# A change to a kernel

A Trainium2 kernel in raw Bass. Each change is traced through the code before it is run; then its result is given, and at the end why.

## The reference

~~~python
import numpy as np
import jax
import jax.numpy as jnp
def _softmax(x, axis=-1):
    return jax.nn.softmax(x, axis=axis)
def _gelu(x):
    return jax.nn.gelu(x, approximate=True)
def _silu(x):
    return jax.nn.silu(x)
def _sigmoid(x):
    return jax.nn.sigmoid(x)
def _layernorm(x, axis=-1, eps=1e-05):
    m = jnp.mean(x, axis=axis, keepdims=True)
    v = jnp.var(x, axis=axis, keepdims=True)
    return (x - m) / jnp.sqrt(v + eps)
def _scatter_add(tgt, idx, src, axis=0):
    return tgt.at[idx].add(src)
def _segment_sum(src, seg, n):
    return jax.ops.segment_sum(src, seg, n)
kernel_name = 'mk_adj_resnorm_d1_adj_r2_907d80'
def setup_inputs(seed: int=0):
    np.random.seed(seed)
    _w = jnp.asarray
    def _rec_inputs():
        import jax
        import jax.numpy as jnp
        _gk = jax.random.key(seed)
        x = -0.000929 + 1 * jax.random.normal(jax.random.fold_in(_gk, 1), (8192, 64), jnp.float32)
        _w = (1.0 + jnp.arange(8192, dtype=jnp.float32)) ** (-0.5)
        _w = _w / _w.mean()
        _pij = jnp.clip(0.000244141 * _w[:, None] * _w[None, :], 0.0, 1.0)
        _a = jax.random.uniform(jax.random.fold_in(_gk, 2), (8192, 8192)) < _pij
        _a = jnp.logical_or(_a, jnp.eye(8192, dtype=bool))
        _af = _a.astype(jnp.float32)
        _af = _af * jax.random.uniform(jax.random.fold_in(_gk, 3), (8192, 8192), jnp.float32, 0.05, 1)
        adj = _af
        return (x, adj)
    x, adj = _rec_inputs()
    def _L0_gnn_setup():
        import jax, jax.numpy as jnp
        import numpy as np
        P_DROP = 0.1
        key = jax.random.key(seed)
        k1, k2, k3 = jax.random.split(key, 3)
        N, D = (8192, 64)
        x = jax.random.normal(k1, (N, D), dtype=jnp.float32)
        adj = jax.random.uniform(k2, (N, N), dtype=jnp.float32)
        u = jax.random.uniform(k3, (N, D), dtype=jnp.float32)
        return {'x': x, 'adj': adj, 'u': u}
    _L0_gnn_all = _L0_gnn_setup()
    _L0_gnn_in = {k: v for k, v in _L0_gnn_all.items() if k in ('u',)}
    del _L0_gnn_all
    return {'x': x, 'adj': adj, 'L0_gnn_u': _L0_gnn_in['u']}
def reference(x, adj, L0_gnn_u):
    import jax
    import jax.numpy as jnp
    def _L0_gnn_ref(x, adj, u):
        import jax, jax.numpy as jnp
        import numpy as np
        P_DROP = 0.1
        keep = (u >= P_DROP).astype(x.dtype)
        x_drop = x * keep / (1.0 - P_DROP)
        return jnp.matmul(adj, x_drop)
    x = _layernorm(x + _L0_gnn_ref(x, adj, L0_gnn_u), axis=-1)
    return x
_drawn_inputs = setup_inputs
def setup_inputs(seed=0):
    import zlib
    import numpy as np
    out = dict(_drawn_inputs(seed))
    spreads = {}
    factors = {}
    for name, (base, spread) in spreads.items():
        noise = np.random.default_rng([zlib.crc32(name.encode()), seed]).standard_normal(out[name].shape)
        drawn = base * np.exp(spread * noise) if base else spread * noise
        out[name] = jnp.asarray(drawn.astype(out[name].dtype))
    for name, factor in factors.items():
        out[name] = (out[name] * factor).astype(out[name].dtype)
    return out
~~~

## The kernel

This version passes the check below.

~~~python
import concourse.bass as bass
from concourse import mybir
from contextlib import ExitStack
N = 8192
D = 64
P = 128
NB = N // P
COLS = 512
CHUNKS = N // COLS
J = COLS // P
SLOTS = 16
PB = NB // SLOTS
NARROW = 2
LAST_J = J // NARROW
LAST_COLS = LAST_J * P
LAST_PB = PB * COLS // LAST_COLS
LAST_SLOTS = NB // LAST_PB
TAIL_PARTS = (4, 4)
FINAL = CHUNKS - 2 + NARROW
XQ = 4
XB = NB // XQ
P_DROP = 0.1
EPS = 1e-5
def graph_layernorm(nc, x, adj, adj_last, u, out):
    fp32 = mybir.dt.float32
    ALU = mybir.AluOpType
    ACT = mybir.ActivationFunctionType
    AX_X = mybir.AxisListType.X
    ctx = ExitStack()
    with ctx:
        def sb(name, shape):
            return ctx.enter_context(nc.sbuf_tensor(name, shape, fp32))
        def pb(name, shape):
            return ctx.enter_context(nc.psum_tensor(name, shape, fp32))
        def sem(name):
            return ctx.enter_context(nc.semaphore(name))
        pieces = [sb(f"piece{s}", [P, PB, COLS]) for s in range(SLOTS)]
        x_sb = sb("x_sb", [P, NB, D])
        u_sb = sb("u_sb", [P, NB, D])
        xdrop = sb("xdrop", [P, NB, D])
        node_sum = sb("node_sum", [P, 2, NB])
        fold = sb("fold", [P, D])
        eps = sb("eps", [P, 1])
        sums_T = sb("sums_T", [P, 2, COLS])
        y = sb("y", [P, 2, J, D])
        squares = sb("squares", [P, J, D])
        square_sum = sb("square_sum", [P, J])
        std = sb("std", [P, J])
        rstd = sb("rstd", [P, J])
        rows = sb("rows", [P, 2, J, D])
        acc = [pb(f"acc{i}", [P, COLS]) for i in range(2)]
        folded = [pb(f"folded{i}", [P, J, D]) for i in range(2)]
        last_parts = [(sum(TAIL_PARTS[:n]), TAIL_PARTS[n]) for n in range(len(TAIL_PARTS))]
        narrow = [piece[:, :, :].rearrange("p b i -> p (b i)").rearrange("p (b i) -> p b i", i=LAST_COLS)
                  for piece in pieces]
        part_in = [sem(f"part_in{n}") for n in range(len(TAIL_PARTS))]
        piece_in = [sem(f"piece_in{s}") for s in range(SLOTS)]
        x_in = [sem(f"x_in{q}") for q in range(XQ)]
        piece_used = sem("piece_used")
        sums_copied = sem("sums_copied")
        folded_ready = sem("folded_ready")
        y_ready = sem("y_ready")
        dropped = sem("dropped")
        fold_zero = sem("fold_zero")
        fold_half = sem("fold_half")
        fold_ready = sem("fold_ready")
        eps_ready = sem("eps_ready")
        masked = sem("masked")
        node_sum_ready = sem("node_sum_ready")
        x_centred = sem("x_centred")
        squares_ready = sem("squares_ready")
        var_ready = sem("var_ready")
        std_ready = sem("std_ready")
        rstd_ready = sem("rstd_ready")
        rows_ready = sem("rows_ready")
        stored = [sem(f"stored{i}") for i in range(2)]
        block = ctx.enter_context(nc.Block())
        @block.sync
        def _(sp):
            def load(c, s):
                sp.dma_start(pieces[s][:, :, :], adj[c * SLOTS + s, :, :, :]).then_inc(piece_in[s], 16)
            for s in range(SLOTS):
                load(0, s)
            with sp.Fori(1, CHUNKS - 1) as c:
                for s in range(SLOTS):
                    sp.wait_ge(piece_used, c * SLOTS + (s + 1 - SLOTS))
                    load(c, s)
            for s in range(SLOTS):
                sp.wait_ge(piece_used, (CHUNKS - 2) * SLOTS + s + 1)
                if s < SLOTS - 1:
                    sp.dma_start(narrow[s], adj_last[s, :, :, :]).then_inc(piece_in[s], 16)
                else:
                    for n, (b, size) in enumerate(last_parts):
                        sp.dma_start(narrow[s][:, b:b + size, :],
                                     adj_last[s, :, b:b + size, :]).then_inc(part_in[n], 16)
        @block.gpsimd
        def _(pool):
            nc.gpsimd.memset(eps[:, :], EPS).then_inc(eps_ready, 1)
            nc.gpsimd.memset(fold[:, :], 0.0).then_inc(fold_zero, 1)
            pool.wait_ge(fold_zero, 1)
            nc.gpsimd.affine_select(out=fold[:, :], in_=fold[:, :], compare_op=ALU.not_equal, fill=1.0, base=0,
                                    pattern=[[-1, D]], channel_multiplier=1).then_inc(fold_half, 1)
            pool.wait_ge(fold_half, 1)
            nc.gpsimd.affine_select(out=fold[:, :], in_=fold[:, :], compare_op=ALU.not_equal, fill=1.0, base=-D,
                                    pattern=[[-1, D]], channel_multiplier=1).then_inc(fold_ready, 1)
        @block.tensor
        def _(pe):
            def products(i, piece, k0, blocks, cols):
                for b in range(blocks):
                    k = k0 + b
                    h = b % 2
                    last = nc.tensor.matmul(acc[i][D * h:D * h + D, 0:cols], xdrop[:, k, :], piece[:, b, :],
                                            start=(k < 2), stop=(k >= NB - 2))
                last.then_inc(piece_used, 1)
            def multiply(c, i, s):
                pe.wait_ge(piece_in[s], c * 16 + 16)
                products(i, pieces[s], s * PB, PB, COLS)
            def fold_rows(c, i, nj=J):
                pe.wait_ge(sums_copied, c + 1)
                for j in range(nj):
                    last = nc.tensor.matmul(folded[i][:, j, :], sums_T[:, i, j * P:j * P + P], fold[:, :],
                                            start=True, stop=True)
                last.then_inc(folded_ready, 1)
            def wide(c, i):
                multiply(c, i, 0)
                fold_rows(c - 1, 1 - i)
                for s in range(1, SLOTS):
                    multiply(c, i, s)
            for s in range(SLOTS):
                if s % (SLOTS // XQ) == 0:
                    pe.wait_ge(dropped, s // (SLOTS // XQ) + 1)
                multiply(0, 0, s)
            pe.wait_ge(fold_ready, 1)
            wide(1, 1)
            with pe.Fori(1, (CHUNKS - 2) // 2) as t:
                for i in range(2):
                    c = t * 2 + i
                    pe.wait_ge(sums_copied, c - 1)
                    wide(c, i)
            pe.wait_ge(sums_copied, CHUNKS - 3)
            wide(CHUNKS - 2, 0)
            for m in range(NARROW):
                c = CHUNKS - 1 + m
                i = c % 2
                pe.wait_ge(sums_copied, c - 1)
                for n in range(LAST_SLOTS):
                    s = m * LAST_SLOTS + n
                    if s < SLOTS - 1:
                        pe.wait_ge(piece_in[s], 16 * CHUNKS)
                        products(i, narrow[s], n * LAST_PB, LAST_PB, LAST_COLS)
                    else:
                        for part, (b, size) in enumerate(last_parts):
                            pe.wait_ge(part_in[part], 16)
                            products(i, narrow[s][:, b:b + size, :], n * LAST_PB + b, size, LAST_COLS)
                    if n == 0:
                        fold_rows(c - 1, 1 - i, nj=LAST_J if m else J)
            fold_rows(FINAL, FINAL % 2, nj=LAST_J)
        @block.scalar
        def _(act):
            for q in range(XQ):
                for dst, src in ((x_sb, x), (u_sb, u)):
                    act.dma_start(dst[:, q * XB:q * XB + XB, :], src[:, q * XB:q * XB + XB, :]).then_inc(x_in[q], 16)
            act.wait_ge(eps_ready, 1)
            def step(c, i, used, block0, again=True, nj=J):
                act.wait_ge(piece_used, used)
                if again:
                    act.wait_ge(folded_ready, c - 1)
                nc.scalar.copy(sums_T[:, i, 0:nj * P], acc[i][:, 0:nj * P]).then_inc(sums_copied, 1)
                act.wait_ge(var_ready, c + 1)
                nc.scalar.activation(std[:, 0:nj], square_sum[:, 0:nj], ACT.Sqrt, bias=eps[:, :],
                                     scale=1.0 / D).then_inc(std_ready, 1)
                act.wait_ge(rows_ready, c + 1)
                act.dma_start(out[:, bass.ds(block0, nj), :], rows[:, i, 0:nj, :]).then_inc(stored[i], 16)
            def wide(c, i, again=True):
                step(c, i, c * SLOTS + SLOTS, c * J, again)
            wide(0, 0, again=False)
            wide(1, 1, again=False)
            with act.Fori(1, (CHUNKS - 2) // 2) as t:
                for i in range(2):
                    wide(t * 2 + i, i)
            wide(CHUNKS - 2, 0)
            for m in range(NARROW):
                c = CHUNKS - 1 + m
                used = (CHUNKS - 1) * SLOTS + (m + 1) * LAST_SLOTS
                if c == FINAL:
                    used += len(TAIL_PARTS) - 1
                step(c, c % 2, used, NB - J + m * LAST_J, nj=LAST_J)
            for i in range(2):
                act.wait_ge(stored[i], 16 * ((FINAL + 2 - i) // 2))
        @block.vector
        def _(dve):
            def quarter(q):
                return slice(q * XB, q * XB + XB)
            def centre(out, in_, q, which, ready):
                n = which * XQ + q + 1
                nc.vector.reduce_sum(node_sum[:, which, quarter(q)], in_[:, quarter(q), :],
                                     AX_X).then_inc(node_sum_ready, 1)
                dve.wait_ge(node_sum_ready, n)
                sums = node_sum[:, which, quarter(q)].unsqueeze(2).to_broadcast([P, XB, D])
                nc.vector.scalar_tensor_tensor(out=out[:, quarter(q), :], in0=sums, scalar=-1.0 / D,
                                               in1=in_[:, quarter(q), :], op0=ALU.mult,
                                               op1=ALU.add).then_inc(ready, 1)
            for q in range(XQ):
                dve.wait_ge(x_in[q], 32)
                nc.vector.scalar_tensor_tensor(out=u_sb[:, quarter(q), :], in0=u_sb[:, quarter(q), :], scalar=P_DROP,
                                               in1=x_sb[:, quarter(q), :], op0=ALU.is_ge,
                                               op1=ALU.mult).then_inc(masked, 1)
                dve.wait_ge(masked, q + 1)
                centre(xdrop, u_sb, q, 0, dropped)
            for q in range(XQ):
                centre(x_sb, x_sb, q, 1, x_centred)
            dve.wait_ge(x_centred, XQ)
            def normalise(c, i, block0, stores=None, nj=J):
                def per_row(v):
                    return v[:, 0:nj].unsqueeze(2).to_broadcast([P, nj, D])
                dve.wait_ge(folded_ready, c + 1)
                nc.vector.scalar_tensor_tensor(out=y[:, i, 0:nj, :], in0=folded[i][:, 0:nj, :],
                                               scalar=1.0 / (1.0 - P_DROP), in1=x_sb[:, bass.ds(block0, nj), :],
                                               op0=ALU.mult, op1=ALU.add).then_inc(y_ready, 1)
                dve.wait_ge(y_ready, c + 1)
                nc.vector.tensor_tensor(squares[:, 0:nj, :], y[:, i, 0:nj, :], y[:, i, 0:nj, :],
                                        ALU.mult).then_inc(squares_ready, 1)
                dve.wait_ge(squares_ready, c + 1)
                nc.vector.reduce_sum(square_sum[:, 0:nj], squares[:, 0:nj, :], AX_X).then_inc(var_ready, 1)
                dve.wait_ge(std_ready, c + 1)
                nc.vector.reciprocal(rstd[:, 0:nj], std[:, 0:nj]).then_inc(rstd_ready, 1)
                if stores is not None:
                    dve.wait_ge(stored[i], stores)
                dve.wait_ge(rstd_ready, c + 1)
                nc.vector.tensor_tensor(rows[:, i, 0:nj, :], y[:, i, 0:nj, :], per_row(rstd),
                                        ALU.mult).then_inc(rows_ready, 1)
                dve.wait_ge(rows_ready, c + 1)
            normalise(0, 0, 0)
            normalise(1, 1, J)
            with dve.Fori(1, (CHUNKS - 2) // 2) as t:
                for i in range(2):
                    c = t * 2 + i
                    normalise(c, i, c * J, stores=t * 16)
            normalise(CHUNKS - 2, 0, (CHUNKS - 2) * J, stores=16 * ((CHUNKS - 2) // 2))
            for m in range(NARROW):
                c = CHUNKS - 1 + m
                normalise(c, c % 2, NB - J + m * LAST_J, stores=16 * (c // 2), nj=LAST_J)
def kernel(x, adj, L0_gnn_u):
    import numpy as np
    import concourse.bacc as bacc
    from concourse.bass_utils import run_bass_kernel_spmd
    nc = bacc.Bacc("TRN2", target_bir_lowering=False, num_devices=1)
    fp32 = mybir.dt.float32
    a = np.asarray(adj).reshape(P, CHUNKS, J, P, SLOTS, PB)[:, :CHUNKS - 1].transpose(1, 4, 3, 5, 2, 0)
    z = np.asarray(adj).reshape(P, CHUNKS, NARROW, LAST_J, P, LAST_SLOTS, LAST_PB)[:, -1].transpose(1, 4, 3, 5, 2, 0)
    arrays = {
        "x": np.ascontiguousarray(x).reshape(P, NB, D),
        "adj": np.ascontiguousarray(a).reshape((CHUNKS - 1) * SLOTS, P, PB, COLS),
        "adj_last": np.ascontiguousarray(z).reshape(SLOTS, P, LAST_PB, LAST_COLS),
        "u": np.ascontiguousarray(L0_gnn_u).reshape(P, NB, D),
    }
    args = [nc.dram_tensor(n, v.shape, fp32, kind="ExternalInput").ap() for n, v in arrays.items()]
    out = nc.dram_tensor("out", (P, NB, D), fp32, kind="ExternalOutput").ap()
    graph_layernorm(nc, *args, out)
    r = run_bass_kernel_spmd(nc, [arrays], core_ids=[0])
    return r.results[0]["out"].reshape(N, D)
~~~

## The check

Each version is built for the chip and then run in the instruction-level simulator with its race detector on. The run must end, and the outputs must be finite and agree with the reference within bounds. A version can fail by a data race, a semaphore race, a deadlock, NaN or inf, wrong values, a read of memory that it has not written, or a refusal by the build. The simulator fills memory that was never written with NaN and refuses most reads of bytes that still belong to an earlier tile.

## Change 1, to the kernel above

~~~diff
--- before.py
+++ after.py
@@ -8,19 +8,19 @@
 COLS = 512
 CHUNKS = N // COLS
 J = COLS // P
-SLOTS = 16
+SLOTS = 4
 PB = NB // SLOTS
 NARROW = 2
 LAST_J = J // NARROW
 LAST_COLS = LAST_J * P
 LAST_PB = PB * COLS // LAST_COLS
 LAST_SLOTS = NB // LAST_PB
-TAIL_PARTS = (4, 4)
 FINAL = CHUNKS - 2 + NARROW
-XQ = 4
-XB = NB // XQ
+GROUP = 4
 P_DROP = 0.1
+KEEP = 1.0 - P_DROP
 EPS = 1e-5
+PARTS = ((26, 6), (15, 17), (14, 11, 7), (2, 8, 6, 5, 4, 3, 2, 2))
 def graph_layernorm(nc, x, adj, adj_last, u, out):
     fp32 = mybir.dt.float32
     ALU = mybir.AluOpType
@@ -36,47 +36,61 @@
             return ctx.enter_context(nc.semaphore(name))
         pieces = [sb(f"piece{s}", [P, PB, COLS]) for s in range(SLOTS)]
         x_sb = sb("x_sb", [P, NB, D])
-        u_sb = sb("u_sb", [P, NB, D])
         xdrop = sb("xdrop", [P, NB, D])
+        rows = sb("rows", [P, NB, D])
         node_sum = sb("node_sum", [P, 2, NB])
         fold = sb("fold", [P, D])
+        lift = sb("lift", [P, P])
         eps = sb("eps", [P, 1])
+        eps_lifted = sb("eps_lifted", [P, 1])
         sums_T = sb("sums_T", [P, 2, COLS])
-        y = sb("y", [P, 2, J, D])
+        y = sb("y", [P, J, D])
         squares = sb("squares", [P, J, D])
         square_sum = sb("square_sum", [P, J])
+        stats = sb("stats", [P, 6])
+        moments = sb("moments", [P, LAST_J, 2])
         std = sb("std", [P, J])
         rstd = sb("rstd", [P, J])
-        rows = sb("rows", [P, 2, J, D])
         acc = [pb(f"acc{i}", [P, COLS]) for i in range(2)]
         folded = [pb(f"folded{i}", [P, J, D]) for i in range(2)]
-        last_parts = [(sum(TAIL_PARTS[:n]), TAIL_PARTS[n]) for n in range(len(TAIL_PARTS))]
+        lifted = pb("lifted", [P, LAST_J, COLS])
         narrow = [piece[:, :, :].rearrange("p b i -> p (b i)").rearrange("p (b i) -> p b i", i=LAST_COLS)
                   for piece in pieces]
-        part_in = [sem(f"part_in{n}") for n in range(len(TAIL_PARTS))]
+        parts = [(s, sum(sizes[:n]), size) for s, sizes in enumerate(PARTS) for n, size in enumerate(sizes)]
         piece_in = [sem(f"piece_in{s}") for s in range(SLOTS)]
-        x_in = [sem(f"x_in{q}") for q in range(XQ)]
+        part_in = [sem(f"part_in{n}") for n in range(len(parts))]
+        x_in = sem("x_in")
+        u_in = sem("u_in")
         piece_used = sem("piece_used")
+        narrow_done = sem("narrow_done")
         sums_copied = sem("sums_copied")
+        half_copied = sem("half_copied")
         folded_ready = sem("folded_ready")
         y_ready = sem("y_ready")
         dropped = sem("dropped")
         fold_zero = sem("fold_zero")
         fold_half = sem("fold_half")
         fold_ready = sem("fold_ready")
+        lift_zero = sem("lift_zero")
+        lift_ready = sem("lift_ready")
         eps_ready = sem("eps_ready")
         masked = sem("masked")
         node_sum_ready = sem("node_sum_ready")
         x_centred = sem("x_centred")
         squares_ready = sem("squares_ready")
         var_ready = sem("var_ready")
+        last_stats = sem("last_stats")
+        last_var0 = sem("last_var0")
+        last_var1 = sem("last_var1")
         std_ready = sem("std_ready")
         rstd_ready = sem("rstd_ready")
         rows_ready = sem("rows_ready")
-        stored = [sem(f"stored{i}") for i in range(2)]
+        stored = sem("stored")
         block = ctx.enter_context(nc.Block())
         @block.sync
         def _(sp):
+            sp.dma_start(x_sb[:, :, :], x[:, :, :]).then_inc(x_in, 16)
+            sp.dma_start(xdrop[:, :, :], u[:, :, :]).then_inc(u_in, 16)
             def load(c, s):
                 sp.dma_start(pieces[s][:, :, :], adj[c * SLOTS + s, :, :, :]).then_inc(piece_in[s], 16)
             for s in range(SLOTS):
@@ -85,17 +99,14 @@
                 for s in range(SLOTS):
                     sp.wait_ge(piece_used, c * SLOTS + (s + 1 - SLOTS))
                     load(c, s)
-            for s in range(SLOTS):
-                sp.wait_ge(piece_used, (CHUNKS - 2) * SLOTS + s + 1)
-                if s < SLOTS - 1:
-                    sp.dma_start(narrow[s], adj_last[s, :, :, :]).then_inc(piece_in[s], 16)
-                else:
-                    for n, (b, size) in enumerate(last_parts):
-                        sp.dma_start(narrow[s][:, b:b + size, :],
-                                     adj_last[s, :, b:b + size, :]).then_inc(part_in[n], 16)
+            for n, (s, b, size) in enumerate(parts):
+                if b == 0:
+                    sp.wait_ge(piece_used, (CHUNKS - 2) * SLOTS + s + 1)
+                sp.dma_start(narrow[s][:, b:b + size, :], adj_last[s, :, b:b + size, :]).then_inc(part_in[n], 16)
         @block.gpsimd
         def _(pool):
             nc.gpsimd.memset(eps[:, :], EPS).then_inc(eps_ready, 1)
+            nc.gpsimd.memset(eps_lifted[:, :], EPS * KEEP * KEEP).then_inc(eps_ready, 1)
             nc.gpsimd.memset(fold[:, :], 0.0).then_inc(fold_zero, 1)
             pool.wait_ge(fold_zero, 1)
             nc.gpsimd.affine_select(out=fold[:, :], in_=fold[:, :], compare_op=ALU.not_equal, fill=1.0, base=0,
@@ -103,18 +114,22 @@
             pool.wait_ge(fold_half, 1)
             nc.gpsimd.affine_select(out=fold[:, :], in_=fold[:, :], compare_op=ALU.not_equal, fill=1.0, base=-D,
                                     pattern=[[-1, D]], channel_multiplier=1).then_inc(fold_ready, 1)
+            nc.gpsimd.memset(lift[:, :], 0.0).then_inc(lift_zero, 1)
+            pool.wait_ge(lift_zero, 1)
+            nc.gpsimd.affine_select(out=lift[:, :], in_=lift[:, :], compare_op=ALU.not_equal, fill=KEEP, base=0,
+                                    pattern=[[-1, P]], channel_multiplier=1).then_inc(lift_ready, 1)
         @block.tensor
         def _(pe):
             def products(i, piece, k0, blocks, cols):
                 for b in range(blocks):
                     k = k0 + b
-                    h = b % 2
+                    h = k % 2
                     last = nc.tensor.matmul(acc[i][D * h:D * h + D, 0:cols], xdrop[:, k, :], piece[:, b, :],
                                             start=(k < 2), stop=(k >= NB - 2))
-                last.then_inc(piece_used, 1)
+                return last
             def multiply(c, i, s):
                 pe.wait_ge(piece_in[s], c * 16 + 16)
-                products(i, pieces[s], s * PB, PB, COLS)
+                products(i, pieces[s], s * PB, PB, COLS).then_inc(piece_used, 1)
             def fold_rows(c, i, nj=J):
                 pe.wait_ge(sums_copied, c + 1)
                 for j in range(nj):
@@ -127,8 +142,7 @@
                 for s in range(1, SLOTS):
                     multiply(c, i, s)
             for s in range(SLOTS):
-                if s % (SLOTS // XQ) == 0:
-                    pe.wait_ge(dropped, s // (SLOTS // XQ) + 1)
+                pe.wait_ge(dropped, s + 1)
                 multiply(0, 0, s)
             pe.wait_ge(fold_ready, 1)
             wide(1, 1)
@@ -143,91 +157,114 @@
                 c = CHUNKS - 1 + m
                 i = c % 2
                 pe.wait_ge(sums_copied, c - 1)
-                for n in range(LAST_SLOTS):
-                    s = m * LAST_SLOTS + n
-                    if s < SLOTS - 1:
-                        pe.wait_ge(piece_in[s], 16 * CHUNKS)
-                        products(i, narrow[s], n * LAST_PB, LAST_PB, LAST_COLS)
-                    else:
-                        for part, (b, size) in enumerate(last_parts):
-                            pe.wait_ge(part_in[part], 16)
-                            products(i, narrow[s][:, b:b + size, :], n * LAST_PB + b, size, LAST_COLS)
-                    if n == 0:
+                for n, (s, b, size) in enumerate(parts):
+                    if s // LAST_SLOTS != m:
+                        continue
+                    k0 = (s % LAST_SLOTS) * LAST_PB + b
+                    pe.wait_ge(part_in[n], 16)
+                    last = products(i, narrow[s][:, b:b + size, :], k0, size, LAST_COLS)
+                    if k0 + size == NB:
+                        last.then_inc(narrow_done, 1)
+                    if k0 == 0:
                         fold_rows(c - 1, 1 - i, nj=LAST_J if m else J)
-            fold_rows(FINAL, FINAL % 2, nj=LAST_J)
+                        if c == FINAL:
+                            pe.wait_ge(lift_ready, 1)
+                            pe.wait_ge(x_centred, SLOTS)
+                            for j in range(LAST_J):
+                                nc.tensor.matmul(lifted[:, j, 0:D], lift[:, :], x_sb[:, NB - LAST_J + j, :],
+                                                 start=True, stop=False)
+            i = FINAL % 2
+            pe.wait_ge(sums_copied, FINAL + 1)
+            nc.tensor.matmul(lifted[:, 0, 0:D], sums_T[:, i, 0:P], fold[:, :],
+                             start=False, stop=True).then_inc(folded_ready, 1)
+            pe.wait_ge(half_copied, 1)
+            nc.tensor.matmul(lifted[:, 1, 0:D], sums_T[:, i, P:2 * P], fold[:, :],
+                             start=False, stop=True).then_inc(folded_ready, 1)
         @block.scalar
         def _(act):
-            for q in range(XQ):
-                for dst, src in ((x_sb, x), (u_sb, u)):
-                    act.dma_start(dst[:, q * XB:q * XB + XB, :], src[:, q * XB:q * XB + XB, :]).then_inc(x_in[q], 16)
-            act.wait_ge(eps_ready, 1)
-            def step(c, i, used, block0, again=True, nj=J):
-                act.wait_ge(piece_used, used)
-                if again:
-                    act.wait_ge(folded_ready, c - 1)
-                nc.scalar.copy(sums_T[:, i, 0:nj * P], acc[i][:, 0:nj * P]).then_inc(sums_copied, 1)
+            act.wait_ge(eps_ready, 2)
+            def spread(c, nj=J):
                 act.wait_ge(var_ready, c + 1)
                 nc.scalar.activation(std[:, 0:nj], square_sum[:, 0:nj], ACT.Sqrt, bias=eps[:, :],
                                      scale=1.0 / D).then_inc(std_ready, 1)
+            def wide(c, i, again=True):
+                act.wait_ge(piece_used, c * SLOTS + SLOTS)
+                if again:
+                    act.wait_ge(folded_ready, c - 1)
+                nc.scalar.copy(sums_T[:, i, :], acc[i][:, :]).then_inc(sums_copied, 1)
+                spread(c)
+            def store(c, first, blocks):
                 act.wait_ge(rows_ready, c + 1)
-                act.dma_start(out[:, bass.ds(block0, nj), :], rows[:, i, 0:nj, :]).then_inc(stored[i], 16)
-            def wide(c, i, again=True):
-                step(c, i, c * SLOTS + SLOTS, c * J, again)
+                act.dma_start(out[:, bass.ds(first, blocks), :], rows[:, bass.ds(first, blocks), :]).then_inc(stored, 16)
             wide(0, 0, again=False)
             wide(1, 1, again=False)
-            with act.Fori(1, (CHUNKS - 2) // 2) as t:
-                for i in range(2):
-                    wide(t * 2 + i, i)
-            wide(CHUNKS - 2, 0)
-            for m in range(NARROW):
-                c = CHUNKS - 1 + m
-                used = (CHUNKS - 1) * SLOTS + (m + 1) * LAST_SLOTS
-                if c == FINAL:
-                    used += len(TAIL_PARTS) - 1
-                step(c, c % 2, used, NB - J + m * LAST_J, nj=LAST_J)
-            for i in range(2):
-                act.wait_ge(stored[i], 16 * ((FINAL + 2 - i) // 2))
+            wide(2, 0)
+            wide(3, 1)
+            store(3, 0, GROUP * J)
+            with act.Fori(1, CHUNKS // GROUP - 1) as g:
+                for n in range(GROUP):
+                    wide(g * GROUP + n, n % 2)
+                store(g * GROUP + (GROUP - 1), g * (GROUP * J), GROUP * J)
+            for n in range(GROUP - 1):
+                wide(CHUNKS - GROUP + n, n % 2)
+            act.wait_ge(narrow_done, 1)
+            act.wait_ge(folded_ready, CHUNKS - 2)
+            nc.scalar.copy(sums_T[:, 1, 0:LAST_COLS], acc[1][:, 0:LAST_COLS]).then_inc(sums_copied, 1)
+            spread(CHUNKS - 1, LAST_J)
+            store(CHUNKS - 1, NB - GROUP * J, GROUP * J - LAST_J)
+            i = FINAL % 2
+            act.wait_ge(narrow_done, 2)
+            act.wait_ge(folded_ready, FINAL - 1)
+            nc.scalar.copy(sums_T[:, i, 0:P], acc[i][:, 0:P]).then_inc(sums_copied, 1)
+            act.wait_ge(folded_ready, FINAL + 1)
+            nc.scalar.activation(squares[:, 0, :], lifted[:, 0, 0:D], ACT.Square, scale=D ** -0.5,
+                                 accum_out=moments[:, 0, 1:2]).then_inc(last_var0, 1)
+            act.wait_ge(last_var0, 1)
+            act.wait_ge(last_var1, 1)
+            nc.scalar.activation(std[:, 0:LAST_J], moments[:, :, 1], ACT.Sqrt,
+                                 bias=eps_lifted[:, :]).then_inc(std_ready, 1)
+            store(FINAL, NB - LAST_J, LAST_J)
+            act.wait_ge(stored, 16 * (CHUNKS // GROUP + 1))
         @block.vector
         def _(dve):
             def quarter(q):
-                return slice(q * XB, q * XB + XB)
+                return slice(q * PB, q * PB + PB)
             def centre(out, in_, q, which, ready):
-                n = which * XQ + q + 1
+                n = which * SLOTS + q + 1
                 nc.vector.reduce_sum(node_sum[:, which, quarter(q)], in_[:, quarter(q), :],
                                      AX_X).then_inc(node_sum_ready, 1)
                 dve.wait_ge(node_sum_ready, n)
-                sums = node_sum[:, which, quarter(q)].unsqueeze(2).to_broadcast([P, XB, D])
+                sums = node_sum[:, which, quarter(q)].unsqueeze(2).to_broadcast([P, PB, D])
                 nc.vector.scalar_tensor_tensor(out=out[:, quarter(q), :], in0=sums, scalar=-1.0 / D,
                                                in1=in_[:, quarter(q), :], op0=ALU.mult,
                                                op1=ALU.add).then_inc(ready, 1)
-            for q in range(XQ):
-                dve.wait_ge(x_in[q], 32)
-                nc.vector.scalar_tensor_tensor(out=u_sb[:, quarter(q), :], in0=u_sb[:, quarter(q), :], scalar=P_DROP,
+            dve.wait_ge(x_in, 16)
+            dve.wait_ge(u_in, 16)
+            for q in range(SLOTS):
+                nc.vector.scalar_tensor_tensor(out=xdrop[:, quarter(q), :], in0=xdrop[:, quarter(q), :], scalar=P_DROP,
                                                in1=x_sb[:, quarter(q), :], op0=ALU.is_ge,
                                                op1=ALU.mult).then_inc(masked, 1)
                 dve.wait_ge(masked, q + 1)
-                centre(xdrop, u_sb, q, 0, dropped)
-            for q in range(XQ):
+                centre(xdrop, xdrop, q, 0, dropped)
+            for q in range(SLOTS):
                 centre(x_sb, x_sb, q, 1, x_centred)
-            dve.wait_ge(x_centred, XQ)
-            def normalise(c, i, block0, stores=None, nj=J):
-                def per_row(v):
-                    return v[:, 0:nj].unsqueeze(2).to_broadcast([P, nj, D])
+            dve.wait_ge(x_centred, SLOTS)
+            def per_row(v, nj):
+                return v[:, 0:nj].unsqueeze(2).to_broadcast([P, nj, D])
+            def normalise(c, i, block0, nj=J):
                 dve.wait_ge(folded_ready, c + 1)
-                nc.vector.scalar_tensor_tensor(out=y[:, i, 0:nj, :], in0=folded[i][:, 0:nj, :],
-                                               scalar=1.0 / (1.0 - P_DROP), in1=x_sb[:, bass.ds(block0, nj), :],
+                nc.vector.scalar_tensor_tensor(out=y[:, 0:nj, :], in0=folded[i][:, 0:nj, :],
+                                               scalar=1.0 / KEEP, in1=x_sb[:, bass.ds(block0, nj), :],
                                                op0=ALU.mult, op1=ALU.add).then_inc(y_ready, 1)
                 dve.wait_ge(y_ready, c + 1)
-                nc.vector.tensor_tensor(squares[:, 0:nj, :], y[:, i, 0:nj, :], y[:, i, 0:nj, :],
+                nc.vector.tensor_tensor(squares[:, 0:nj, :], y[:, 0:nj, :], y[:, 0:nj, :],
                                         ALU.mult).then_inc(squares_ready, 1)
                 dve.wait_ge(squares_ready, c + 1)
                 nc.vector.reduce_sum(square_sum[:, 0:nj], squares[:, 0:nj, :], AX_X).then_inc(var_ready, 1)
                 dve.wait_ge(std_ready, c + 1)
                 nc.vector.reciprocal(rstd[:, 0:nj], std[:, 0:nj]).then_inc(rstd_ready, 1)
-                if stores is not None:
-                    dve.wait_ge(stored[i], stores)
                 dve.wait_ge(rstd_ready, c + 1)
-                nc.vector.tensor_tensor(rows[:, i, 0:nj, :], y[:, i, 0:nj, :], per_row(rstd),
+                nc.vector.tensor_tensor(rows[:, bass.ds(block0, nj), :], y[:, 0:nj, :], per_row(rstd, nj),
                                         ALU.mult).then_inc(rows_ready, 1)
                 dve.wait_ge(rows_ready, c + 1)
             normalise(0, 0, 0)
@@ -235,11 +272,22 @@
             with dve.Fori(1, (CHUNKS - 2) // 2) as t:
                 for i in range(2):
                     c = t * 2 + i
-                    normalise(c, i, c * J, stores=t * 16)
-            normalise(CHUNKS - 2, 0, (CHUNKS - 2) * J, stores=16 * ((CHUNKS - 2) // 2))
-            for m in range(NARROW):
-                c = CHUNKS - 1 + m
-                normalise(c, c % 2, NB - J + m * LAST_J, stores=16 * (c // 2), nj=LAST_J)
+                    normalise(c, i, c * J)
+            normalise(CHUNKS - 2, 0, (CHUNKS - 2) * J)
+            normalise(CHUNKS - 1, 1, NB - J, nj=LAST_J)
+            i = FINAL % 2
+            dve.wait_ge(narrow_done, 2)
+            dve.wait_ge(folded_ready, FINAL - 1)
+            nc.vector.tensor_copy(sums_T[:, i, P:2 * P], acc[i][:, P:2 * P]).then_inc(half_copied, 1)
+            dve.wait_ge(folded_ready, FINAL + 2)
+            nc.vector.bn_stats(stats[:, :], lifted[:, 1, 0:D]).then_inc(last_stats, 1)
+            dve.wait_ge(last_stats, 1)
+            nc.vector.bn_aggr(moments[:, 1, :], stats[:, :]).then_inc(last_var1, 1)
+            dve.wait_ge(std_ready, FINAL + 1)
+            nc.vector.reciprocal(rstd[:, 0:LAST_J], std[:, 0:LAST_J]).then_inc(rstd_ready, 1)
+            dve.wait_ge(rstd_ready, FINAL + 1)
+            nc.vector.tensor_tensor(rows[:, NB - LAST_J:NB, :], lifted[:, :, 0:D], per_row(rstd, LAST_J),
+                                    ALU.mult).then_inc(rows_ready, 1)
 def kernel(x, adj, L0_gnn_u):
     import numpy as np
     import concourse.bacc as bacc
~~~

### Trace

1. The hunks, in order.
- Constants: SLOTS 4, PB 16, LAST_PB 32, LAST_SLOTS 2, FINAL 16, GROUP 4, PARTS.
- Buffers: `u_sb` is removed. `rows` becomes [P,64,64] and `y` is single. New are `lift`, `eps_lifted`, `stats`, `moments`, PSUM `lifted` [P,2,512], and several semaphores.
- SP: loads x and u (u into `xdrop`), and loads the tail in parts.
- GpSimd: writes `eps_lifted` and `lift`.
- PE: `h = k % 2`, increments move to the callers, the tail counts `narrow_done`, and four matmuls write `lifted`.
- ScalarE: grouped stores on `stored`, half copy of `acc[0]`, Square with accumulator, Sqrt.
- VectorE: in-place mask and centring, `stores` waits removed, the other half copy of `acc[0]`, `bn_stats`/`bn_aggr`.

2. Space. Pieces are 4 × 32768 = 131072 bytes. `x_sb`, `xdrop` and `rows` add 49152, and the rest is under 8 KiB. The total is about 184 KiB against about 208 KiB. PSUM takes 2 + 2 + 2 of 8 banks. The change declares 4 + 15 + 26 semaphores, against 16 + 2 + 4 + 19 before.

3. Tail parts. The rows of PARTS sum to 26+6, 15+17, 14+11+7 and 2+8+6+5+4+3+2+2, each 32 = LAST_PB. Slots 0 and 1 serve m=0, slots 2 and 3 serve m=1. Offsets such as b=15 are odd, and `h = k % 2` keeps even k on partitions 0-63 and odd k on 64-127. `k0 + size == NB` holds for (s=1, 47+17) and (s=3, 62+2), so `narrow_done` reaches 1, then 2. Each part has its own `part_in[n]`.

4. `piece_used`. There are 15 wide chunks × 4 = 60 increments. SP at c=1, s=0 waits for 4+1−4 = 1, and at c=13, s=3 for 52. At c=14, s=3 it waits for 56. The tail waits for 57..60, each the last use of that slot by chunk 14. ScalarE `wide(c)` waits for 4c+4, which is 60 at c=14. All are reachable.

5. Prologue. Is `xdrop` read before it is final? The mask follows `x_in` and `u_in` at 16. `centre` follows `masked`, and PE waits for `dropped >= s+1` before reading blocks 16s..16s+15, which is quarter s. Does centring `x_sb` overwrite a quarter the mask still reads? All masks are complete by `dve.wait_ge(masked, q + 1)` at q=3. `eps_ready` is awaited only at 2, its full count.

6. ScalarE loop. It runs chunks 0-3, then `Fori(1, 3)` for 4-11, then 12-14 with i = 0, 1, 0, then chunk 15. Stores cover blocks 0-15, 16-31, 32-47, 48-61 and 62-63. That is five DMAs, and the only wait is for 16×5 = 80. `rows` is written once per block, so the removed `stored[i]` waits guard nothing now.

The earlier `step` waited for `rows_ready` every chunk. Can `spread(c+1)` now overwrite `std` while the reciprocal of c reads it? It waits for `var_ready >= c+2`, which VectorE raises only after its `rstd_ready` and `rows_ready` waits at c+1. The single `y` is covered by `dve.wait_ge(rows_ready, c + 1)`. No cycle forms: copy(c+1) comes after spread(c), which needs fold(c). PE issues fold(c) after the first slot of chunk c+1, needing only `sums_copied >= c+1`.

7. `folded[i]` reuse. Fold c+2 waits for `sums_copied >= c+3`. That copy sits behind `spread(c+1)`, whose `var_ready >= c+2` wait comes after VectorE read `folded[i]` for c. The chain holds.

8. `lifted`. Row j lies at byte 2048·j, so each j has its own bank. The two `start=True` matmuls therefore do not clear each other's bits. They follow `lift_ready` and `x_centred >= 4`. The sum is KEEP·x + adj·xdrop = KEEP·y, and `EPS * KEEP * KEEP` matches that scale. Square with scale D^-0.5 accumulates Σv²/64. `folded_ready` is 16 after fold 15, then 17 and 18. ScalarE reads bank j=0 after 17, while PE writes bank j=1. VectorE's `bn_stats` reads j=1 after 18. Its final read of both banks follows `std_ready >= 17`, which follows `last_var0`. Does Square overwrite `squares[:, 0, :]` under chunk 15's reduce? ScalarE has already passed `var_ready >= 16`. `moments[:, 0, 1]` and `moments[:, 1, 1]` are both written before the Sqrt waits pass. Whether `bn_aggr` puts variance at index 1, the Trainium skill does not say.

9. The two final copies from `acc[0]` (i = 16 % 2 = 0).
- ScalarE: `act.wait_ge(narrow_done, 2)`, `act.wait_ge(folded_ready, FINAL - 1)`, then `nc.scalar.copy(sums_T[:, i, 0:P], acc[i][:, 0:P])`.
- VectorE: the same two waits, then `nc.vector.tensor_copy(sums_T[:, i, P:2 * P], acc[i][:, P:2 * P])`.

`acc[0]` is [128, 512] fp32, 2 KiB per partition, which is one bank. ScalarE reads bytes 0-511 and VectorE reads bytes 512-1023, both on all four quadrants.

Does any semaphore order the two reads? ScalarE's copy raises `sums_copied` to 17, and only PE waits on it. VectorE's copy raises `half_copied`, and again only PE waits on it. Before its copy, VectorE's latest wait on ScalarE is `std_ready >= 16`, from the earlier Sqrt. Before its copy, ScalarE's latest wait on VectorE is `rows_ready >= 16`, from the earlier multiply. Neither wait covers the other engine's copy. Both engines are released by the same increment, `narrow_done` reaching 2, so they start together.

The Trainium skill, page "PSUM — Partial Sum Buffer", states that two different engines on one bank and quadrant collide. It says this includes a ScalarE read against a VectorE read, and reads of disjoint columns. The pair is an unordered PSUM bank conflict in the program on every schedule.

10. Remaining writes. Both copies overwrite `sums_T[:, 0]` after `folded_ready >= 15`, the end of fold 14 that read it, and in disjoint columns. PE's chunk 16 writes `acc[0]` after `sums_copied >= 15`. VectorE's last reciprocal follows `rows_ready >= 16`, and the last store waits for 17.

11. Weighing. Space, counts, tail indexing and the `lifted` groups close on printed lines. No printed operand breaks a stated engine rule, though builder handling of `bn_stats`, `bn_aggr` and `accum_out` is not shown. The one fault followed to its end is step 9: ScalarE and VectorE read bank `acc[0]` with nothing between them. The forecast is a data race of the PSUM bank kind. A pass is likely only if the detector lets two readers share a bank.

Verdict before the run: it fails with a data race (chance of passing: 30 in 100).

### Result

The version failed with a data race.

~~~text
PsumBankConflict: PSUM bank conflict (core 0): DVE READ(acc0) and the earlier Activation READ(acc0) both use PSUM bank 0, partitions 0-31, and nothing orders them: the earlier instruction is Activation instruction #37 and engine DVE is only synchronized with Activation instructions through #35.
Prior Instruction I-804 : ACT TensorCopy wait:S[folded_ready]>=15 out=[dt.float32@sums_T_set:[[1024, 128], [1, 128]]] in=[dt.float32@acc0_set:[[512, 128], [1, 128]]]  update:S[sums_copied]++1
Current Instruction I-951 : DVE TensorCopy wait:S[folded_ready]>=15 out=[dt.float32@sums_T_set+128:[[1024, 128], [1, 128]]] in=[dt.float32@acc0_set+128:[[512, 128], [1, 128]]]  update:S[half_copied]++1
~~~

## Trying a fix

Step 9 found this fault: the message's Activation READ(acc0), I-804, is the ScalarE half copy, and DVE READ(acc0), I-951, is the `half_copied` copy, both in bank 0. DVE is synchronized only through Activation #35, before #37. The repair makes VectorE wait for `sums_copied >= FINAL + 1`.

~~~diff
--- before.py
+++ after.py
@@ -279,4 +279,5 @@
             dve.wait_ge(narrow_done, 2)
             dve.wait_ge(folded_ready, FINAL - 1)
+            dve.wait_ge(sums_copied, FINAL + 1)
             nc.vector.tensor_copy(sums_T[:, i, P:2 * P], acc[i][:, P:2 * P]).then_inc(half_copied, 1)
             dve.wait_ge(folded_ready, FINAL + 2)
~~~

ScalarE's copy raises `sums_copied` to 17 on completion, so VectorE's read of bank 0 comes after it. No cycle forms: that copy needs `rows_ready >= 16`, which VectorE has already supplied, and nothing from `half_copied`. The two rows of `lifted` lie in separate banks and the final multiply follows Square. What remains open is how the hidden tail behaves, chiefly `bn_aggr`'s output order and `accum_out`; that weighs less than the closed order. Chance of passing: 88 in 100.

The patched version passed the check.

The run confirms that the added wait orders the two half copies of `acc[0]`, and that the rest of the tail passes; the patched version was not run on a chip. The patch cures the fault and keeps the split between ScalarE and VectorE. What it gives up is the overlap of the two copies. The forecast of the try called the tail hidden; its code is printed in full, and what the builder does with `bn_stats`, `bn_aggr` and `accum_out` was not shown.

## Why change 1 failed

The deciding rule comes from the Trainium skill, page "PSUM — Partial Sum Buffer": two engines must not access one bank and quadrant at once, even as two reads of disjoint columns. Before the change, ScalarE alone read `acc`, in `step`, so its own queue kept those reads apart. On a chip the two reads could collide if they overlap: that page reports a collision error, and that colliding readers mostly get wrong data (not run for this kernel).

The trace in hindsight. The forecast of the trace was right, and step 9 decided it.

Step 2 is false in one count: "4 + 15 + 26 semaphores". The change declares 27 single semaphores, `x_in` through `stored`, so 4 + 15 + 27 = 46. This had no effect on the verdict.

The first result settles the doubt of step 11: the detector does not let two engines read one bank unordered. Steps 8 and 11 left `bn_stats`, `bn_aggr`, `accum_out` and the variance index open. The patched version keeps those lines, so they build and the output agrees with the reference within the bounds in the simulator.

To carry over. When a change splits a PSUM evacuation between ScalarE and VectorE, work out the bank and quadrants of each half. Disjoint columns of one bank, on quadrants that both halves share, need an order by semaphores between the two engines, or a single engine for both reads.
